# A change to a kernel

A Trainium2 kernel in raw Bass. Each change is traced through the code before it is run; then its result is given, and at the end why.

## The inputs

From the reference program:

~~~python
kernel_name = 'mk_perceiver_d1_seqx_r2_7d2ef6'
~~~

The reference program's inputs, by name, type and shape:

~~~text
x: float32 [8, 64, 512]
ctx_768: float32 [8, 1601, 384]
L0_xattn_Wq: float32 [512, 512]
L0_xattn_bq: float32 [512]
L0_xattn_Wk: float32 [512, 384]
L0_xattn_bk: float32 [512]
L0_xattn_Wv: float32 [512, 384]
L0_xattn_bv: float32 [512]
L0_xattn_Wo: float32 [512, 512]
L0_xattn_bo: float32 [512]
L0_attn_Wq: float32 [512, 512]
L0_attn_bq: float32 [512]
L0_attn_Wk: float32 [512, 512]
L0_attn_bk: float32 [512]
L0_attn_Wv: float32 [512, 512]
L0_attn_bv: float32 [512]
L0_attn_Wo: float32 [512, 512]
L0_attn_bo: float32 [512]
L0_ffn_Wg: float32 [8, 512]
L0_ffn_We: float32 [8, 512, 512]
L0_ffn_be: float32 [8, 512]
~~~

## The kernel

This version passes the check below. Parts that the changes do not touch are left out, as marked.

~~~python
from contextlib import ExitStack
import concourse.bass as bass
from concourse import mybir
ALU = mybir.AluOpType
ACT = mybir.ActivationFunctionType
AX = mybir.AxisListType
F32 = mybir.dt.float32
F16 = mybir.dt.float16
U32 = mybir.dt.uint32
P = 128
B, NQ, D = 8, 64, 512
NKV, DC = 1601, 384
H = 16
HD = D // H
E = 8
KD = D // P
KC = DC // P
NCH = 4
CH = -(-NKV // NCH)
NPAD = NCH * CH - NKV
TP = NCH * CH
NT = -(-NKV // P)
LAST = NKV - (NT - 1) * P
TT = B * NQ // P
NP = H // 2
RING = 4
WS = 16.0
SCALE = 1.0 / float(HD) ** 0.5
EPS = 1e-5
GROUPS = [(0, 4), (4, 4), (8, 4), (12, 1)]
VJOBS = [(0, 2), (2, 2), (4, 2), (6, 2), (8, 2), (10, 1), (11, 1), (12, 1)]
def perceiver_kernel(nc, x, ctxt, wq, wk, wv, wop, bq, bk, bvp, bo,
                     wq2, wk2, wv2, wo2, bq2, bk2, bv2, bo2, wg, we, be, consts, out):
    with ExitStack() as ctx:
        def sb(name, shape, dt=F32):
            return ctx.enter_context(nc.sbuf_tensor(name, shape, dt))
        def sem(name):
            return ctx.enter_context(nc.semaphore(name))
        banks = ctx.enter_context(nc.psum_tensor("banks", [P, NCH + RING, 512], F32))
        scores, ring = banks[:, 0:NCH, :], banks[:, NCH:, :]
        ctx_raw = sb("ctx_raw", [P, KC * TP])
        raw = ctx_raw[:].rearrange("p (k t) -> p k t", k=KC)
        ctx_hi = sb("ctx_hi", [P, 2, KC, TP], F16)
        ctx_lo = sb("ctx_lo", [P, 2, KC, TP], F16)
# ... lines 45 to 47 left out
        vx = kv_mem[:, 2 * kw:2 * (kw + vw)].bitcast(F16).rearrange("p (t g h f) -> p t g h f", t=NT, g=NP, h=2)
        wkv_hi = sb("wkv_hi", [P, 2, KC, D], F16)
        wkv_lo = sb("wkv_lo", [P, 2, KC, D], F16)
        qbd_hi = sb("qbd_hi", [P, B, KD, P], F16)
        qbd_lo = sb("qbd_lo", [P, B, KD, P], F16)
        qcur_hi = sb("qcur_hi", [P, 2, NP, P], F16)
        qcur_lo = sb("qcur_lo", [P, 2, NP, P], F16)
        probs = sb("probs", [P, TP])
# ... lines 56 to 58 left out
        xs = sb("xs", [P, TT, D])
        zt_hi = sb("zt_hi", [P, KD, TT * P], F16)
        zt_lo = sb("zt_lo", [P, KD, TT * P], F16)
        w_mem = sb("w_mem", [P, 2, KD, D], F16)
        wq_raw = kv_mem[:, 0:KD * D].rearrange("p (k n) -> p k n", k=KD)
        wk_raw = o_all[:].rearrange("p b n -> p (b n)")[:, 0:KC * D].rearrange("p (k n) -> p k n", k=KC)
        wv_raw = probs[:, 0:KC * D].rearrange("p (k n) -> p k n", k=KC)
        stages = [ctx_raw[:, i * KD * D:(i + 1) * KD * D].rearrange("p (k n) -> p k n", k=KD) for i in range(2)]
        def halves(mem):
            v = mem.rearrange("p (h k n) -> p h k n", h=2, k=KD)
            return v[:, 0], v[:, 1]
        def of_ctx(c, par):
            return halves(c[:, par].rearrange("p k t -> p (k t)")[:, 0:2 * KD * D])
        w_slots = [(w_mem[:, 0], w_mem[:, 1]), of_ctx(ctx_hi, 0), of_ctx(ctx_lo, 0), of_ctx(ctx_hi, 1), of_ctx(ctx_lo, 1)]
        e_slots = [halves(q[:].rearrange("p b c m -> p (b c m)")) for q in (qbd_hi, qbd_lo)]
        at = [0]
        def late(words):
            at[0] += words
            assert at[0] <= 2 * kw + 2 * vw
            return kv_mem[:, at[0] - words:at[0]]
# ... lines 79 to 91 left out
        be_sb = sb("be_sb", [E, D])
        wg_raw = sb("wg_raw", [P, KD, E])
        wg_hl = sb("wg_hl", [P, 2, KD, E], F16)
        lg = sb("lg", [P, 16, TT, E])
        m8 = sb("m8", [P, TT, 8])
        gate = sb("gate", [P, 8, TT])
        cwt = sb("cwt", [E, TT, P])
        bqk = sb("bqk", [P, 2, KD])
        braw = sb("braw", [P, 3, KD])
# ... lines 101 to 114 left out
        rinv = sb("rinv", [P, 2])
        o_low = sb("o_low", [P, 2 * HD])
        raw_in = [sem(f"raw_in{k}") for k in range(KC)]
        x_in, small_in, wq_in, wk_in, wv_in = (sem(n) for n in ("x_in", "small_in", "wq_in", "wk_in", "wv_in"))
        ctx_hi_ok, ctx_lo_ok = sem("ctx_hi_ok"), sem("ctx_lo_ok")
        w_hi_ok, w_lo_ok = sem("w_hi_ok"), sem("w_lo_ok")
        setup_ok = sem("setup_ok")
        half_ok = sem("half_ok")
        ln_step = sem("ln_step")
        rstd_ok = sem("rstd_ok")
        xn_ok = sem("xn_ok")
        ring_full, hi_ok, ring_free = sem("ring_full"), sem("hi_ok"), sem("ring_free")
        s_full, s_max, mx_ok, exp_ok = sem("s_full"), sem("s_max"), sem("mx_ok"), sem("exp_ok")
        o_low_ok = sem("o_low_ok")
        rs_ok, rinv_ok, q_ok = sem("rs_ok"), sem("rinv_ok"), sem("q_ok")
        PRE = TT + KD + 2 * NCH + len(VJOBS)
        PER_B = 8 * 9
        PRE_HI = PRE
        PER_B_HI = 8 * 8
        assert PRE % RING == 0 and PER_B % RING == 0
        def fillers(g):
            r = g % 4
            hf = 1 if g < 4 else 0
            jobs = [("k", 2 * hf + r // 2, 2 * (r % 2)), ("k", 2 * hf + r // 2, 2 * (r % 2) + 1)]
            return jobs + [("v", hf) + v for v in VJOBS[2 * r:2 * r + 2]]
        P3 = ((0, 0), (0, 1), (1, 0))
        st_in = [sem(f"st_in{i}") for i in range(2)]
        row_in = sem("row_in")
        wg_in = sem("wg_in")
        hi2_ok, lo2_ok = sem("hi2_ok"), sem("lo2_ok")
# ... lines 145 to 153 left out
        lg_full, gate_step, d_ok, e_ok, cw_ok, cwt_full, cwt_ok, be_full, be_ok = (
            sem(n) for n in ("lg_full", "gate_step", "d_ok", "e_ok", "cw_ok", "cwt_full", "cwt_ok", "be_full", "be_ok"))
        moe_full, acc_ok, out_ok = sem("moe_full"), sem("acc_ok"), sem("out_ok")
        WSTEPS = [0, 1, 2, 4, 5]
        NW = len(w_slots)
        ODD = 4
        def tail_sync(sp):
            for i, row in enumerate((bo, bk2, bv2, bo2)):
                sp.dma_start(rowb[:, i, :], row.to_broadcast([P, D])).then_inc(row_in, 16)
            sp.dma_start(be_sb[:], be).then_inc(row_in, 16)
            sp.dma_start(wg_raw[:], wg).then_inc(wg_in, 16)
            sp.wait_ge(ctx_lo_ok, B * KC)
            for i, w in enumerate((wop, wk2, wv2, wq2, wo2)):
                if i >= 2:
                    sp.wait_ge(lo2_ok, i - 1)
                sp.dma_start(stages[i % 2], w).then_inc(st_in[i % 2], 16)
            for i in range(NW, NW + 2):
                sp.wait_ge(lo2_ok, i - 1)
                sp.dma_start(stages[i % 2], we[i - NW]).then_inc(st_in[i % 2], 16)
            with sp.Fori(0, (E - 2) // 2) as j:
                for p in range(2):
                    sp.wait_ge(lo2_ok, j * 2 + (NW + 1 + p))
                    sp.dma_start(stages[(NW + p) % 2], we[bass.ds(j * 2 + (2 + p), 1)].rearrange("o p k n -> (o p) k n")).then_inc(st_in[(NW + p) % 2], 16)
            for t in range(TT):
                sp.wait_ge(acc_ok, E * TT + t + 1)
                sp.dma_start(out[t], xs[:, t, :]).then_inc(out_ok, 16)
            sp.wait_ge(out_ok, 16 * TT)
        def slot_of(i):
            return w_slots[i] if i < NW else e_slots[(i - NW) % 2]
        def weight_hi(act, i, landed):
            act.wait_ge(st_in[i % 2], landed)
            nc.scalar.mul(slot_of(i)[0], stages[i % 2], WS).then_inc(hi2_ok, 1)
        def weight_lo(dve, i, n):
            dve.wait_ge(hi2_ok, n)
            hi, lo = slot_of(i)
            nc.vector.scalar_tensor_tensor(lo, stages[i % 2], WS, hi, ALU.mult, ALU.subtract).then_inc(lo2_ok, 1)
# ... lines 190 to 200 left out
        def zt_by(w, t, bank, full):
            s = slice(t * P, (t + 1) * P)
            split_mm(banks[:, bank, :], [(zt_hi[:, k, s], zt_lo[:, k, s]) for k in range(KD)],
                     [(w[0][:, k, :], w[1][:, k, :]) for k in range(KD)]).then_inc(full, 1)
        def tail_tensor(pe):
# ... lines 206 to 270 left out
                pe.wait_ge(x_ok, 2 * TT)
                split_mm(banks[:, 0, t * E:(t + 1) * E], [(zt_hi[:, k, s], zt_lo[:, k, s]) for k in range(KD)],
                         [(wg_hl[:, 0, k, :], wg_hl[:, 1, k, :]) for k in range(KD)]).then_inc(lg_full, 1)
            pe.wait_ge(cw_ok, 1)
            for t in range(TT):
                mm = nc.tensor.transpose(banks[0:E, 1, t * P:(t + 1) * P], lg[:, 15, t, :], ident)
            mm.then_inc(cwt_full, 1)
            pe.wait_ge(cwt_ok, 1)
            pe.wait_ge(row_in, 16 * 5)
            for t in range(TT):
                nc.tensor.matmul(banks[:, ODD + t, :], cwt[:, t, :], be_sb[:], start=True, stop=True).then_inc(be_full, 1)
            with pe.Fori(0, E // 2) as j:
                for p in range(2):
                    pe.wait_ge(lo2_ok, j * 2 + (NW + 1 + p))
                    for t in range(TT):
                        pe.wait_ge(acc_ok, j * 8 + (4 * p + t + 1))
                        zt_by(e_slots[p], t, 4 * p + t, moe_full)
        def tail_scalar(act):
# ... lines 289 to 296 left out
            def zt_high(n, base):
                t = n % TT
                act.wait_ge(zt_full, n + 1)
                nc.scalar.copy(zt_hi[:, :, t * P:(t + 1) * P], banks[:, base + t, :].rearrange("p (k t) -> p k t", k=KD)).then_inc(zt_hi_ok, 1)
            for t in range(TT):
                zt_high(t, 0)
            for m in range(2 * TT):
                act.wait_ge(neg_ok, m + 1)
                nc.scalar.activation(exq[:, m % 2, :], neg[:, m % 2, :], ACT.Exp).then_inc(ex_ok, 1)
            for t in range(TT):
                zt_high(TT + t, ODD)
            for t in range(TT):
                zt_high(2 * TT + t, ODD)
            for i in range(NW, NW + 2):
                weight_hi(act, i, 16 * (i // 2 + 1))
            act.wait_ge(d_ok, 1)
            nc.scalar.activation(gate[:, 3, :], gate[:, 2, :], ACT.Exp).then_inc(e_ok, 1)
            act.wait_ge(cwt_full, 1)
            nc.scalar.copy(cwt[:], banks[0:E, 1, :].rearrange("e (t p) -> e t p", t=TT)).then_inc(cwt_ok, 1)
            with act.Fori(0, (E - 2) // 2) as j:
                for p in range(2):
# ... lines 318 to 321 left out
        def tail_vector(dve):
# ... lines 323 to 411 left out
            for t in range(TT):
                dve.wait_ge(zt_hi_ok, TT + t + 1)
                zt_low(dve, t, banks[:, ODD + t, :]).then_inc(zt_ok, 1)
            dve.wait_ge(xb_ok, 2)
            norm_all(2 * TT, 2 * TT, 0)
            for i in range(NW, NW + 2):
                weight_lo(dve, i, i + 1)
            gating(dve)
            for t in range(TT):
                dve.wait_ge(be_full, t + 1)
                nc.vector.tensor_tensor(xs[:, t, :], banks[:, ODD + t, :], xs[:, t, :], ALU.add).then_inc(acc_ok, 1)
            def add_expert(e, p, t):
                dve.wait_ge(moe_full, e * TT + (t + 1))
                dve.wait_ge(acc_ok, e * TT + (t + 1))
                nc.vector.scalar_tensor_tensor(xs[:, t, :], banks[:, 4 * p + t, :], lg[:, 14, t, bass.ds(e, 1)], xs[:, t, :],
                                               ALU.mult, ALU.add).then_inc(acc_ok, 1)
            with dve.Fori(0, (E - 2) // 2) as j:
                for p in range(2):
                    for t in range(TT):
                        add_expert(j * 2 + p, p, t)
                    weight_lo(dve, NW + 2 + p, j * 2 + (NW + 3 + p))
            for p in range(2):
                for t in range(TT):
                    add_expert(E - 2 + p, p, t)
        def gating(dve):
            steps = [0]
            def step(ins):
                steps[0] += 1
                ins.then_inc(gate_step, 1)
                dve.wait_ge(gate_step, steps[0])
            def wide(a):
                return a.unsqueeze(2).to_broadcast([P, TT, E])
            L, eq, key, one1, l2, eq2, key2, one2, c1, c2 = (lg[:, i, :, :] for i in range(10))
            cw, cws = lg[:, 15, :, :], lg[:, 14, :, :]
            first, second, delta, ex, den, w1, w2 = (gate[:, i, :] for i in range(7))
            revs = rev.unsqueeze(1).to_broadcast([P, TT, E])
            dve.wait_ge(lg_full, TT)
            step(nc.vector.tensor_scalar(L, banks[:, 0, 0:TT * E].rearrange("p (t e) -> p t e", t=TT), 1.0 / WS, None, ALU.mult))
            for t in range(TT):
                m = nc.vector.max(m8[:, t, :], L[:, t, :])
            step(m)
            m1, m2 = m8[:, :, 0:1].to_broadcast([P, TT, E]), m8[:, :, 1:2].to_broadcast([P, TT, E])
            nc.vector.tensor_tensor(delta, m8[:, :, 1], m8[:, :, 0], ALU.subtract).then_inc(d_ok, 1)
            step(nc.vector.tensor_tensor(eq, L, m1, ALU.is_equal))
            step(nc.vector.tensor_tensor(key, eq, revs, ALU.mult))
            step(nc.vector.tensor_reduce(first, key, AX.X, ALU.max))
            step(nc.vector.tensor_tensor(one1, key, wide(first), ALU.is_equal))
            step(nc.vector.scalar_tensor_tensor(l2, one1, -3e38, L, ALU.mult, ALU.add))
            step(nc.vector.tensor_tensor(eq2, l2, m2, ALU.is_equal))
            step(nc.vector.tensor_tensor(key2, eq2, revs, ALU.mult))
            step(nc.vector.tensor_reduce(second, key2, AX.X, ALU.max))
            step(nc.vector.tensor_tensor(one2, key2, wide(second), ALU.is_equal))
            dve.wait_ge(e_ok, 1)
            step(nc.vector.tensor_scalar(den, ex, 1.0, None, ALU.add))
            step(nc.vector.reciprocal(w1, den))
            step(nc.vector.tensor_tensor(w2, ex, w1, ALU.mult))
            nc.vector.tensor_tensor(c1, one1, wide(w1), ALU.mult)
            step(nc.vector.tensor_tensor(c2, one2, wide(w2), ALU.mult))
            nc.vector.tensor_tensor(cw, c1, c2, ALU.add).then_inc(cw_ok, 1)
            dve.wait_ge(cw_ok, 1)
            step(nc.vector.tensor_scalar(cws, cw, 1.0 / WS, None, ALU.mult))
        block = ctx.enter_context(nc.Block())
        @block.sync
        def _(sp):
            sp.dma_start(xs[:], x).then_inc(x_in, 16)
            sp.dma_start(cst[:], consts).then_inc(small_in, 16)
            sp.dma_start(braw[:, 0, :], bq).then_inc(small_in, 16)
            sp.dma_start(braw[:, 1, :], bk).then_inc(small_in, 16)
            sp.dma_start(braw[:, 2, :], bq2).then_inc(small_in, 16)
            sp.dma_start(bvr[:], bvp).then_inc(small_in, 16)
            sp.dma_start(wq_raw, wq).then_inc(wq_in, 16)
            sp.dma_start(wk_raw, wk).then_inc(wk_in, 16)
            for k in range(KC):
                sp.dma_start(raw[:, k, :], ctxt[0, :, k, :]).then_inc(raw_in[k], 16)
            sp.dma_start(wv_raw, wv).then_inc(wv_in, 16)
            with sp.Fori(1, B) as b:
                for k in range(KC):
                    sp.wait_ge(ctx_lo_ok, b * KC - KC + k + 1)
                    sp.dma_start(raw[:, k, :], ctxt[bass.ds(b, 1), :, k, :].rearrange("o p t -> (o p) t")).then_inc(raw_in[k], 16)
            tail_sync(sp)
        def split_lo(pool, k, par, n):
            pool.wait_ge(ctx_hi_ok, n)
            nc.gpsimd.tensor_tensor(ctx_lo[:, par, k, :], raw[:, k, :], ctx_hi[:, par, k, :],
                                    ALU.subtract).then_inc(ctx_lo_ok, 1)
        @block.gpsimd
        def _(pool):
            nc.gpsimd.memset(half[:], -0.5).then_inc(half_ok, 1)
            nc.gpsimd.memset(qbd_hi[:].bitcast(U32), 0).then_inc(setup_ok, 1)
            nc.gpsimd.memset(qbd_lo[:].bitcast(U32), 0).then_inc(setup_ok, 1)
            for t in range(TT):
                pool.wait_ge(ln_step, 3 * t + 3)
                if t == 0:
                    pool.wait_ge(half_ok, 1)
                nc.gpsimd.tensor_tensor(rstd[:, t:t + 1], veps[:, t:t + 1], half[:], ALU.pow).then_inc(rstd_ok, 1)
            for k in range(KC):
                split_lo(pool, k, 0, k + 1)
            with pool.Fori(0, TT - 1) as j:
                for par in (1, 0):
                    for k in range(KC):
                        split_lo(pool, k, par, j * (2 * KC) + (KC + (1 - par) * KC + k + 1))
            for k in range(KC):
                split_lo(pool, k, 1, (B - 1) * KC + k + 1)
            tail_pool(pool)
        def split_mm(dst, lhs, rhs, first=True, last=True):
            n = len(lhs) * 3
            i = 0
            for (lh, ll), (rh, rl) in zip(lhs, rhs):
                for a, b in P3:
                    mm = nc.tensor.matmul(dst, (lh, ll)[a], (rh, rl)[b],
                                          start=first and i == 0, stop=last and i == n - 1)
                    i += 1
            return mm
        def project(job, par, bank):
            if job[0] == "k":
                _, c, n = job
                t = slice(n * CH, (n + 1) * CH)
                return split_mm(ring[:, bank, 0:CH],
                                [(wkv_hi[:, 0, k, c * P:(c + 1) * P], wkv_lo[:, 0, k, c * P:(c + 1) * P]) for k in range(KC)],
                                [(ctx_hi[:, par, k, t], ctx_lo[:, par, k, t]) for k in range(KC)])
            _, hf, t0, nt = job
            f = slice(hf * 256, hf * 256 + 256)
            for i in range(nt):
                m = P if t0 + i < NT - 1 else LAST
                t = slice((t0 + i) * P, (t0 + i) * P + m)
                mm = split_mm(ring[0:m, bank, i * 256:(i + 1) * 256],
                              [(ctx_hi[:, par, k, t], ctx_lo[:, par, k, t]) for k in range(KC)],
                              [(wkv_hi[:, 1, k, f], wkv_lo[:, 1, k, f]) for k in range(KC)])
            return mm
        def pair_scores(g, par, n):
            for i, q in enumerate((qcur_hi, qcur_lo)):
                mm = nc.tensor.matmul(scores[:, n, 0:CH], q[:, par, g, :], kx[:, g, n * CH:(n + 1) * CH],
                                      start=i == 0, stop=i == 1)
            return mm
        @block.tensor
        def _(pe):
# ... lines 547 to 554 left out
            for c in range(KD):
                pe.wait_ge(ring_free, TT)
                split_mm(ring[:, n % RING, :],
                         [(w_mem[:, 0, k, c * P:(c + 1) * P], w_mem[:, 1, k, c * P:(c + 1) * P]) for k in range(KD)],
                         [(zt_hi[:, k, :], zt_lo[:, k, :]) for k in range(KD)]).then_inc(ring_full, 1)
                n += 1
            pe.wait_ge(ctx_lo_ok, KC)
            pe.wait_ge(w_lo_ok, 3)
            for g in range(4, 8):
                for job in fillers(g):
                    pe.wait_ge(ring_free, n - RING + 1)
                    project(job, 0, n % RING).then_inc(ring_full, 1)
                    n += 1
            pe.wait_ge(q_ok, 1)
            for m in range(NCH):
                mm = pair_scores(0, 0, m)
            mm.then_inc(s_full, 1)
            def batch(i, par, final):
                n0 = i * PER_B + PRE
                n = 0
                for g in range(NP):
                    nxt_par, nxt_g = (par, g + 1) if g < NP - 1 else (1 - par, 0)
                    more = not (final and g == NP - 1)
                    pe.wait_ge(exp_ok, i * NP + (g + 1))
                    if g == NP - 1 and more:
                        pe.wait_ge(q_ok, i + 2)
                    for m, (t0, nt) in enumerate(GROUPS):
                        pe.wait_ge(ring_free, n0 + (n - RING + 1))
                        for t in range(t0, t0 + nt):
                            w = P if t < NT - 1 else LAST
                            mm = nc.tensor.transpose(ring[0:w, n % RING, (t - t0) * P:(t - t0 + 1) * P],
                                                     probs[:, t * P:t * P + w], ident)
                        mm.then_inc(ring_full, 1)
                        n += 1
                        if more:
                            mm = pair_scores(nxt_g, nxt_par, m)
                    if more:
                        mm.then_inc(s_full, 1)
                    if not (final and g >= 4):
                        if g == 4:
                            pe.wait_ge(ctx_lo_ok, i * KC + 2 * KC)
                        for job in fillers(g):
                            pe.wait_ge(ring_free, n0 + (n - RING + 1))
                            project(job, par if g < 4 else 1 - par, n % RING).then_inc(ring_full, 1)
                            n += 1
                        t3 = n - 5
                    else:
                        t3 = n - 1
                    pe.wait_ge(ring_free, n0 + (t3 + 1))
                    pe.wait_ge(ring_free, n0 + (n - RING + 1))
                    for t in range(NT):
                        w = P if t < NT - 1 else LAST
                        for a, pt in enumerate((pt_hi, pt_lo)):
                            mm = nc.tensor.matmul(ring[:, n % RING, 0:P], pt[0:w, t, :],
                                                  vx[0:w, t, g, :, :].rearrange("p h f -> p (h f)"),
                                                  start=t == 0 and a == 0, stop=t == NT - 1 and a == 1)
                    mm.then_inc(ring_full, 1)
                    n += 1
                return n
# ... lines 614 to 631 left out
        def exponentials(act, par, n):
            act.wait_ge(s_max, n)
            nc.scalar.activation(probs[:].rearrange("p (a b) -> p a b", a=NCH), scores[:, :, 0:CH], ACT.Exp,
                                 bias=nmx[:, par:par + 1], scale=SCALE / (WS * WS),
                                 accum_out=psums[:, par:par + 1]).then_inc(exp_ok, 1)
        @block.scalar
        def _(act):
            for t in range(TT):
                act.wait_ge(ring_full, t + 1)
                nc.scalar.copy(zt_hi[:, :, t * P:(t + 1) * P], ring[:, t, :].rearrange("p (k t) -> p k t", k=KD)).then_inc(hi_ok, 1)
            n = TT
            act.wait_ge(setup_ok, 3)
            for c in range(KD):
                act.wait_ge(ring_full, n + 1)
                for h in range(4):
                    r = slice(32 * h, 32 * h + 32)
                    a = nc.scalar.activation(qbd_hi[r, :, c, 64 * (h % 2):64 * (h % 2) + 64],
                                             ring[r, n % RING, :].rearrange("p (b q) -> p b q", b=B),
                                             ACT.Identity, bias=bqk[r, 0, c:c + 1])
                a.then_inc(hi_ok, 1)
                n += 1
            for g in range(4, 8):
                for job in fillers(g):
                    act.wait_ge(ring_full, n + 1)
                    hi_job(job, n % RING).then_inc(hi_ok, 1)
                    n += 1
            exponentials(act, 0, 1)
            def batch(i, par, final):
                n0 = i * PER_B + PRE
                n = 0
                for g in range(NP):
                    for t0, nt in GROUPS:
                        act.wait_ge(ring_full, n0 + (n + 1))
                        w = P if t0 + nt < NT else LAST
                        nc.scalar.copy(pt_hi[0:w, t0:t0 + nt, :], ring[0:w, n % RING, 0:nt * P].rearrange("p (t q) -> p t q", t=nt)).then_inc(hi_ok, 1)
                        n += 1
                    jobs = [] if final and g >= 4 else fillers(g)
                    for m, job in enumerate(jobs):
                        act.wait_ge(ring_full, n0 + (n + 1))
                        hi_job(job, n % RING).then_inc(hi_ok, 1)
                        n += 1
                        if m == 0:
                            exponentials(act, (g + 1) % 2, i * NP + (g + 2))
                    if not jobs and g < NP - 1:
                        exponentials(act, (g + 1) % 2, i * NP + (g + 2))
                    n += 1
                    if final and g in WSTEPS:
                        w = WSTEPS.index(g)
                        weight_hi(act, w, 16 * (w // 2 + 1))
            with act.Fori(0, TT - 1) as j:
                for par in (0, 1):
                    batch(j * 2 + par, par, False)
            batch(B - 2, 0, False)
            batch(B - 1, 1, True)
            tail_scalar(act)
# ... lines 687 to 697 left out
            return nc.vector.tensor_tensor(vx[0:m, t0:t0 + nt, 4 * hf:4 * hf + 4, 1, :],
                                           ring[0:m, bank, 0:nt * 256].rearrange("p (t g f) -> p t g f", t=nt, g=4),
                                           vx[0:m, t0:t0 + nt, 4 * hf:4 * hf + 4, 0, :], ALU.subtract)
        def split_weight(dve, src, hi, lo, n):
            nc.vector.tensor_scalar(hi, src, WS, None, ALU.mult).then_inc(w_hi_ok, 1)
            dve.wait_ge(w_hi_ok, n + 1)
            nc.vector.scalar_tensor_tensor(lo, src, WS, hi, ALU.mult, ALU.subtract).then_inc(w_lo_ok, 1)
        def norm_stats(dve, t, n):
            nc.vector.bn_stats(stats[:, t, :], xs[:, t, :]).then_inc(ln_step, 1)
            dve.wait_ge(ln_step, 3 * n + 1)
            nc.vector.bn_aggr(mv[:, t, :], stats[:, t, :]).then_inc(ln_step, 1)
            dve.wait_ge(ln_step, 3 * n + 2)
            nc.vector.tensor_scalar(veps[:, t:t + 1], mv[:, t, 1:2], EPS, None, ALU.add).then_inc(ln_step, 1)
        def norm_rows(dve, t, n):
            dve.wait_ge(rstd_ok, n + 1)
            nc.vector.tensor_scalar(xn[:, t, :], xs[:, t, :], mv[:, t, 0:1], rstd[:, t:t + 1],
                                    ALU.subtract, ALU.mult).then_inc(xn_ok, 1)
        def zt_low(dve, t, bank):
            s = slice(t * P, (t + 1) * P)
            return nc.vector.tensor_tensor(zt_lo[:, :, s], bank.rearrange("p (k t) -> p k t", k=KD), zt_hi[:, :, s],
                                           ALU.subtract)
        def pair_max(dve, par, n):
            dve.wait_ge(s_full, n)
            nc.vector.tensor_reduce(mx[:, par:par + 1], scores[:, :, 0:CH], AX.XY, ALU.max).then_inc(mx_ok, 1)
            dve.wait_ge(mx_ok, n)
            nc.vector.tensor_scalar(nmx[:, par:par + 1], mx[:, par:par + 1], -SCALE / (WS * WS), None,
                                    ALU.mult).then_inc(s_max, 1)
        def pair_norm(dve, par, n):
            dve.wait_ge(exp_ok, n)
            nc.vector.scalar_tensor_tensor(rsum[:, par:par + 1], probs[:, NKV - 1:NKV], float(-NPAD),
                                           psums[:, par:par + 1], ALU.mult, ALU.add).then_inc(rs_ok, 1)
            dve.wait_ge(rs_ok, n)
            nc.vector.reciprocal(rinv[:, par:par + 1], rsum[:, par:par + 1]).then_inc(rinv_ok, 1)
        def place_queries(par, b):
            for cur, bd_all in ((qcur_hi, qbd_hi), (qcur_lo, qbd_lo)):
                for i in range(2):
                    for o in range(2):
                        d = nc.vector.tensor_copy(cur[64 * o:64 * o + 64, par:par + 1, i::2, :],
                                                  bd_all[64 * i:64 * i + 64, bass.ds(b, 1), :, :])
            return d
        def ctx_high(dve, k, par, landed):
            dve.wait_ge(raw_in[k], landed)
            nc.vector.tensor_copy(ctx_hi[:, par, k, :], raw[:, k, :]).then_inc(ctx_hi_ok, 1)
        @block.vector
        def _(dve):
            dve.wait_ge(x_in, 16)
            for t in range(TT):
                norm_stats(dve, t, t)
            dve.wait_ge(small_in, 16 * 5)
            nc.vector.tensor_scalar(bvs[:], bvr[:], WS, None, ALU.mult)
            nc.vector.tensor_scalar(bqk[:], braw[:, 0:2, :], WS, None, ALU.mult).then_inc(setup_ok, 1)
            dve.wait_ge(wq_in, 16)
            split_weight(dve, wq_raw, w_mem[:, 0], w_mem[:, 1], 0)
            for t in range(TT):
                norm_rows(dve, t, t)
            for t in range(TT):
                dve.wait_ge(hi_ok, t + 1)
                zt_low(dve, t, ring[:, t, :]).then_inc(ring_free, 1)
            dve.wait_ge(wk_in, 16)
            split_weight(dve, wk_raw, wkv_hi[:, 0], wkv_lo[:, 0], 1)
            for k in range(KC):
                ctx_high(dve, k, 0, 16)
            dve.wait_ge(wv_in, 16)
            split_weight(dve, wv_raw, wkv_hi[:, 1], wkv_lo[:, 1], 2)
            dve.wait_ge(setup_ok, 3)
            n = TT
            for c in range(KD):
                dve.wait_ge(hi_ok, n + 1)
                for h in range(4):
                    r = slice(32 * h, 32 * h + 32)
                    col = slice(64 * (h % 2), 64 * (h % 2) + 64)
                    v = nc.vector.scalar_tensor_tensor(qbd_lo[r, :, c, col], ring[r, n % RING, :].rearrange("p (b q) -> p b q", b=B),
                                                       bqk[r, 0, c:c + 1], qbd_hi[r, :, c, col], ALU.add, ALU.subtract)
                v.then_inc(ring_free, 1)
                n += 1
            dve.wait_ge(ring_free, n)
            place_queries(0, 0).then_inc(q_ok, 1)
            for g in range(4, 8):
                for job in fillers(g):
                    dve.wait_ge(hi_ok, n + 1)
                    lo_job(job, n % RING).then_inc(ring_free, 1)
                    n += 1
            pair_max(dve, 0, 1)
            pair_norm(dve, 0, 1)
            def batch(i, par, final):
                n0, h0 = i * PER_B + PRE, i * PER_B_HI + PRE
                n = h = 0
                for g in range(NP):
                    for t0, nt in GROUPS:
                        dve.wait_ge(hi_ok, h0 + (h + 1))
                        w = P if t0 + nt < NT else LAST
                        nc.vector.tensor_tensor(pt_lo[0:w, t0:t0 + nt, :], ring[0:w, n % RING, 0:nt * P].rearrange("p (t q) -> p t q", t=nt),
                                                pt_hi[0:w, t0:t0 + nt, :], ALU.subtract).then_inc(ring_free, 1)
                        n, h = n + 1, h + 1
                    if not (final and g == NP - 1):
                        pair_max(dve, (g + 1) % 2, i * NP + (g + 2))
                    jobs = [] if final and g >= 4 else fillers(g)
                    for m, job in enumerate(jobs):
                        dve.wait_ge(hi_ok, h0 + (h + 1))
                        lo_job(job, n % RING).then_inc(ring_free, 1)
                        n, h = n + 1, h + 1
                        if m == 2:
                            pair_norm(dve, (g + 1) % 2, i * NP + (g + 2))
                    if not jobs and not (final and g == NP - 1):
                        pair_norm(dve, (g + 1) % 2, i * NP + (g + 2))
                    if g < KC and not final:
                        ctx_high(dve, g, 1 - par, i * 16 + 32)
                    if g == 4 and not final:
                        place_queries(1 - par, i + 1).then_inc(q_ok, 1)
                    if final and g in WSTEPS:
                        w = WSTEPS.index(g)
                        weight_lo(dve, w, w + 1)
                    if final and g == 6:
                        dve.wait_ge(wg_in, 16)
                        nc.vector.tensor_scalar(wg_hl[:, 0], wg_raw[:], WS, None, ALU.mult).then_inc(wg_ok, 1)
                        dve.wait_ge(wg_ok, 1)
                        nc.vector.scalar_tensor_tensor(wg_hl[:, 1], wg_raw[:], WS, wg_hl[:, 0], ALU.mult, ALU.subtract).then_inc(wg_ok, 1)
                        dve.wait_ge(row_in, 16 * 5)
                        for t in range(TT):
                            d = nc.vector.tensor_tensor(xs[:, t, :], xs[:, t, :], rowb[:, 0, :], ALU.add)
                        d.then_inc(xb_ok, 1)
                    dve.wait_ge(ring_full, n0 + (n + 1))
                    dve.wait_ge(rinv_ok, i * NP + (g + 1))
                    nc.vector.tensor_scalar(o_low[:], ring[:, n % RING, 64:128], rinv[:, g % 2:g % 2 + 1], None,
                                            ALU.mult).then_inc(o_low_ok, 1)
                    dve.wait_ge(o_low_ok, i * NP + (g + 1))
                    for s in range(2):
                        r, f = slice(64 * s, 64 * s + 64), slice(HD * s, HD * s + HD)
                        v = nc.vector.scalar_tensor_tensor(o_all[r, bass.ds(i, 1), g * HD:(g + 1) * HD],
                                                           ring[r, n % RING, f].unsqueeze(1), rinv[r, g % 2:g % 2 + 1],
                                                           o_low[r, f].unsqueeze(1), ALU.mult, ALU.add)
                    v.then_inc(ring_free, 1)
                    n += 1
# ... lines 831 to 836 left out
_INS = ["x", "ctxt", "wq", "wk", "wv", "wop", "bq", "bk", "bvp", "bo",
        "wq2", "wk2", "wv2", "wo2", "bq2", "bk2", "bv2", "bo2", "wg", "we", "be", "consts"]
def kernel(**inputs):
# ... lines 840 to 846 left out
    def columns(b):
        return b.reshape(-1, P).T
    def pairs(w):
        return w.reshape(2, 4, 2, HD, -1).transpose(1, 3, 0, 2, 4).reshape(P, 2, 2, -1)
# ... lines 851 to 853 left out
    consts = np.concatenate([np.eye(P, dtype=np.float32),
                             (grid[:, None] // HD == grid[None, :] // HD).astype(np.float32),
                             np.tile(np.arange(E, 0, -1, dtype=np.float32), (P, 1))], axis=1)
# ... lines 857 to 869 left out
    for name in _INS:
        v = np.ascontiguousarray(laid[name])
        arrays[f"in_{name}"] = v
        args.append(nc.dram_tensor(f"in_{name}", v.shape, mybir.dt.from_np(v.dtype), kind="ExternalInput").ap())
    args.append(nc.dram_tensor("out_x", (TT, P, D), F32, kind="ExternalOutput").ap())
# ... lines 875 to 878 left out
~~~

## The check

Each version is built for the chip and then run in the instruction-level simulator with its race detector on. The run must end, and the outputs must be finite and agree with the reference within bounds. A version can fail by a data race, a semaphore race, a deadlock, NaN or inf, wrong values, a read of memory that it has not written, or a refusal by the build. The simulator fills memory that was never written with NaN and refuses most reads of bytes that still belong to an earlier tile.

## Change 1, to the kernel above

~~~diff
--- before.py
+++ after.py
@@ -48,8 +48,8 @@
         vx = kv_mem[:, 2 * kw:2 * (kw + vw)].bitcast(F16).rearrange("p (t g h f) -> p t g h f", t=NT, g=NP, h=2)
         wkv_hi = sb("wkv_hi", [P, 2, KC, D], F16)
         wkv_lo = sb("wkv_lo", [P, 2, KC, D], F16)
-        qbd_hi = sb("qbd_hi", [P, B, KD, P], F16)
-        qbd_lo = sb("qbd_lo", [P, B, KD, P], F16)
+        q_all = sb("q_all", [P, 2, KD, TT * P], F16)
+        e_mem = sb("e_mem", [P, 2, KD, D], F16)
         qcur_hi = sb("qcur_hi", [P, 2, NP, P], F16)
         qcur_lo = sb("qcur_lo", [P, 2, NP, P], F16)
         probs = sb("probs", [P, TP])
@@ -70,7 +70,7 @@
         def of_ctx(c, par):
             return halves(c[:, par].rearrange("p k t -> p (k t)")[:, 0:2 * KD * D])
         w_slots = [(w_mem[:, 0], w_mem[:, 1]), of_ctx(ctx_hi, 0), of_ctx(ctx_lo, 0), of_ctx(ctx_hi, 1), of_ctx(ctx_lo, 1)]
-        e_slots = [halves(q[:].rearrange("p b c m -> p (b c m)")) for q in (qbd_hi, qbd_lo)]
+        e_slots = [(m[:, 0], m[:, 1]) for m in (q_all, e_mem)]
         at = [0]
         def late(words):
             at[0] += words
@@ -115,11 +115,12 @@
         rinv = sb("rinv", [P, 2])
         o_low = sb("o_low", [P, 2 * HD])
         raw_in = [sem(f"raw_in{k}") for k in range(KC)]
-        x_in, small_in, wq_in, wk_in, wv_in = (sem(n) for n in ("x_in", "small_in", "wq_in", "wk_in", "wv_in"))
+        x_in = [sem(f"x_in{t}") for t in range(TT)]
+        small_in, wq_in, wk_in, wv_in = (sem(n) for n in ("small_in", "wq_in", "wk_in", "wv_in"))
         ctx_hi_ok, ctx_lo_ok = sem("ctx_hi_ok"), sem("ctx_lo_ok")
         w_hi_ok, w_lo_ok = sem("w_hi_ok"), sem("w_lo_ok")
         setup_ok = sem("setup_ok")
-        half_ok = sem("half_ok")
+        half_ok, bias_ok = sem("half_ok"), sem("bias_ok")
         ln_step = sem("ln_step")
         rstd_ok = sem("rstd_ok")
         xn_ok = sem("xn_ok")
@@ -154,7 +155,7 @@
         lg_full, gate_step, d_ok, e_ok, cw_ok, cwt_full, cwt_ok, be_full, be_ok = (
             sem(n) for n in ("lg_full", "gate_step", "d_ok", "e_ok", "cw_ok", "cwt_full", "cwt_ok", "be_full", "be_ok"))
         moe_full, acc_ok, out_ok = sem("moe_full"), sem("acc_ok"), sem("out_ok")
-        WSTEPS = [0, 1, 2, 4, 5]
+        WSTEPS = {0: [0], 1: [1], 2: [2], 4: [3], 5: [4], 6: [5], 7: [6]}
         NW = len(w_slots)
         ODD = 4
         def tail_sync(sp):
@@ -271,15 +272,22 @@
                 pe.wait_ge(x_ok, 2 * TT)
                 split_mm(banks[:, 0, t * E:(t + 1) * E], [(zt_hi[:, k, s], zt_lo[:, k, s]) for k in range(KD)],
                          [(wg_hl[:, 0, k, :], wg_hl[:, 1, k, :]) for k in range(KD)]).then_inc(lg_full, 1)
+            pe.wait_ge(lo2_ok, NW + 1)
+            for t in range(TT):
+                zt_by(e_slots[0], t, ODD + t, moe_full)
             pe.wait_ge(cw_ok, 1)
             for t in range(TT):
                 mm = nc.tensor.transpose(banks[0:E, 1, t * P:(t + 1) * P], lg[:, 15, t, :], ident)
             mm.then_inc(cwt_full, 1)
+            pe.wait_ge(row_in, 16 * 5)
+            pe.wait_ge(lo2_ok, NW + 2)
             pe.wait_ge(cwt_ok, 1)
-            pe.wait_ge(row_in, 16 * 5)
-            for t in range(TT):
-                nc.tensor.matmul(banks[:, ODD + t, :], cwt[:, t, :], be_sb[:], start=True, stop=True).then_inc(be_full, 1)
-            with pe.Fori(0, E // 2) as j:
+            for t in (0, 1, 2, 3):
+                nc.tensor.matmul(banks[:, t, :], cwt[:, t, :], be_sb[:], start=True, stop=True).then_inc(be_full, 1)
+            for t in range(TT):
+                pe.wait_ge(acc_ok, TT + t + 1)
+                zt_by(e_slots[1], t, ODD + t, moe_full)
+            with pe.Fori(1, E // 2) as j:
                 for p in range(2):
                     pe.wait_ge(lo2_ok, j * 2 + (NW + 1 + p))
                     for t in range(TT):
@@ -307,8 +315,6 @@
                 zt_high(TT + t, ODD)
             for t in range(TT):
                 zt_high(2 * TT + t, ODD)
-            for i in range(NW, NW + 2):
-                weight_hi(act, i, 16 * (i // 2 + 1))
             act.wait_ge(d_ok, 1)
             nc.scalar.activation(gate[:, 3, :], gate[:, 2, :], ACT.Exp).then_inc(e_ok, 1)
             act.wait_ge(cwt_full, 1)
@@ -414,25 +420,32 @@
                 zt_low(dve, t, banks[:, ODD + t, :]).then_inc(zt_ok, 1)
             dve.wait_ge(xb_ok, 2)
             norm_all(2 * TT, 2 * TT, 0)
-            for i in range(NW, NW + 2):
-                weight_lo(dve, i, i + 1)
             gating(dve)
             for t in range(TT):
+                dve.wait_ge(moe_full, t + 1)
+                nc.vector.scalar_tensor_tensor(xs[:, t, :], banks[:, ODD + t, :], lg[:, 14, t, 0:1], xs[:, t, :],
+                                               ALU.mult, ALU.add).then_inc(acc_ok, 1)
+            for t in range(TT):
                 dve.wait_ge(be_full, t + 1)
-                nc.vector.tensor_tensor(xs[:, t, :], banks[:, ODD + t, :], xs[:, t, :], ALU.add).then_inc(acc_ok, 1)
-            def add_expert(e, p, t):
+                dve.wait_ge(acc_ok, t + 1)
+                nc.vector.tensor_tensor(xs[:, t, :], banks[:, t, :], xs[:, t, :], ALU.add).then_inc(acc_ok, 1)
+            def add_expert(e, bank, t):
                 dve.wait_ge(moe_full, e * TT + (t + 1))
                 dve.wait_ge(acc_ok, e * TT + (t + 1))
-                nc.vector.scalar_tensor_tensor(xs[:, t, :], banks[:, 4 * p + t, :], lg[:, 14, t, bass.ds(e, 1)], xs[:, t, :],
+                nc.vector.scalar_tensor_tensor(xs[:, t, :], banks[:, bank + t, :], lg[:, 14, t, bass.ds(e, 1)], xs[:, t, :],
                                                ALU.mult, ALU.add).then_inc(acc_ok, 1)
-            with dve.Fori(0, (E - 2) // 2) as j:
+            weight_lo(dve, NW + 2, NW + 3)
+            for t in range(TT):
+                add_expert(1, ODD, t)
+            weight_lo(dve, NW + 3, NW + 4)
+            with dve.Fori(1, E // 2 - 1) as j:
                 for p in range(2):
                     for t in range(TT):
-                        add_expert(j * 2 + p, p, t)
+                        add_expert(j * 2 + p, 4 * p, t)
                     weight_lo(dve, NW + 2 + p, j * 2 + (NW + 3 + p))
             for p in range(2):
                 for t in range(TT):
-                    add_expert(E - 2 + p, p, t)
+                    add_expert(E - 2 + p, 4 * p, t)
         def gating(dve):
             steps = [0]
             def step(ins):
@@ -471,9 +484,16 @@
             dve.wait_ge(cw_ok, 1)
             step(nc.vector.tensor_scalar(cws, cw, 1.0 / WS, None, ALU.mult))
         block = ctx.enter_context(nc.Block())
+        def first_high(act, landed, src, parts):
+            act.wait_ge(landed, 16)
+            nc.scalar.mul(parts[0], src, WS).then_inc(w_hi_ok, 1)
+        def first_low(dve, src, parts, n):
+            dve.wait_ge(w_hi_ok, n + 1)
+            nc.vector.scalar_tensor_tensor(parts[1], src, WS, parts[0], ALU.mult, ALU.subtract).then_inc(w_lo_ok, 1)
         @block.sync
         def _(sp):
-            sp.dma_start(xs[:], x).then_inc(x_in, 16)
+            for t in range(TT):
+                sp.dma_start(xs[:, t, :], x[:, t, :]).then_inc(x_in[t], 16)
             sp.dma_start(cst[:], consts).then_inc(small_in, 16)
             sp.dma_start(braw[:, 0, :], bq).then_inc(small_in, 16)
             sp.dma_start(braw[:, 1, :], bk).then_inc(small_in, 16)
@@ -496,14 +516,14 @@
         @block.gpsimd
         def _(pool):
             nc.gpsimd.memset(half[:], -0.5).then_inc(half_ok, 1)
-            nc.gpsimd.memset(qbd_hi[:].bitcast(U32), 0).then_inc(setup_ok, 1)
-            nc.gpsimd.memset(qbd_lo[:].bitcast(U32), 0).then_inc(setup_ok, 1)
+            nc.gpsimd.memset(qcur_hi[:].bitcast(U32), 0).then_inc(setup_ok, 1)
+            nc.gpsimd.memset(qcur_lo[:].bitcast(U32), 0).then_inc(setup_ok, 1)
             for t in range(TT):
                 pool.wait_ge(ln_step, 3 * t + 3)
                 if t == 0:
                     pool.wait_ge(half_ok, 1)
                 nc.gpsimd.tensor_tensor(rstd[:, t:t + 1], veps[:, t:t + 1], half[:], ALU.pow).then_inc(rstd_ok, 1)
-            for k in range(KC):
+            for k in range(1, KC):
                 split_lo(pool, k, 0, k + 1)
             with pool.Fori(0, TT - 1) as j:
                 for par in (1, 0):
@@ -559,16 +579,20 @@
                          [(zt_hi[:, k, :], zt_lo[:, k, :]) for k in range(KD)]).then_inc(ring_full, 1)
                 n += 1
             pe.wait_ge(ctx_lo_ok, KC)
-            pe.wait_ge(w_lo_ok, 3)
+            pe.wait_ge(w_lo_ok, 2)
             for g in range(4, 8):
+                if g == 7:
+                    pe.wait_ge(q_ok, 1)
+                    pe.wait_ge(ring_free, n - 4)
+                    for m in range(NCH):
+                        mm = pair_scores(0, 0, m)
+                    mm.then_inc(s_full, 1)
                 for job in fillers(g):
+                    if g == 4 and job[0] == "v":
+                        pe.wait_ge(w_lo_ok, 3)
                     pe.wait_ge(ring_free, n - RING + 1)
                     project(job, 0, n % RING).then_inc(ring_full, 1)
                     n += 1
-            pe.wait_ge(q_ok, 1)
-            for m in range(NCH):
-                mm = pair_scores(0, 0, m)
-            mm.then_inc(s_full, 1)
             def batch(i, par, final):
                 n0 = i * PER_B + PRE
                 n = 0
@@ -637,25 +661,29 @@
         @block.scalar
         def _(act):
             for t in range(TT):
+                if t == 2:
+                    first_high(act, wq_in, wq_raw, (w_mem[:, 0], w_mem[:, 1]))
                 act.wait_ge(ring_full, t + 1)
                 nc.scalar.copy(zt_hi[:, :, t * P:(t + 1) * P], ring[:, t, :].rearrange("p (k t) -> p k t", k=KD)).then_inc(hi_ok, 1)
             n = TT
-            act.wait_ge(setup_ok, 3)
+            act.wait_ge(bias_ok, 1)
+            first_high(act, wk_in, wk_raw, (wkv_hi[:, 0], wkv_lo[:, 0]))
             for c in range(KD):
+                if c:
+                    act.wait_ge(raw_in[c - 1], 16)
+                    nc.scalar.copy(ctx_hi[:, 0, c - 1, :], raw[:, c - 1, :]).then_inc(ctx_hi_ok, 1)
                 act.wait_ge(ring_full, n + 1)
-                for h in range(4):
-                    r = slice(32 * h, 32 * h + 32)
-                    a = nc.scalar.activation(qbd_hi[r, :, c, 64 * (h % 2):64 * (h % 2) + 64],
-                                             ring[r, n % RING, :].rearrange("p (b q) -> p b q", b=B),
-                                             ACT.Identity, bias=bqk[r, 0, c:c + 1])
-                a.then_inc(hi_ok, 1)
+                nc.scalar.activation(q_all[:, 0, c, :], ring[:, n % RING, :], ACT.Identity,
+                                     bias=bqk[:, 0, c:c + 1]).then_inc(hi_ok, 1)
                 n += 1
+            first_high(act, wv_in, wv_raw, (wkv_hi[:, 1], wkv_lo[:, 1]))
             for g in range(4, 8):
+                if g == 7:
+                    exponentials(act, 0, 1)
                 for job in fillers(g):
                     act.wait_ge(ring_full, n + 1)
                     hi_job(job, n % RING).then_inc(hi_ok, 1)
                     n += 1
-            exponentials(act, 0, 1)
             def batch(i, par, final):
                 n0 = i * PER_B + PRE
                 n = 0
@@ -675,8 +703,7 @@
                     if not jobs and g < NP - 1:
                         exponentials(act, (g + 1) % 2, i * NP + (g + 2))
                     n += 1
-                    if final and g in WSTEPS:
-                        w = WSTEPS.index(g)
+                    for w in WSTEPS.get(g, ()) if final else ():
                         weight_hi(act, w, 16 * (w // 2 + 1))
             with act.Fori(0, TT - 1) as j:
                 for par in (0, 1):
@@ -698,10 +725,6 @@
             return nc.vector.tensor_tensor(vx[0:m, t0:t0 + nt, 4 * hf:4 * hf + 4, 1, :],
                                            ring[0:m, bank, 0:nt * 256].rearrange("p (t g f) -> p t g f", t=nt, g=4),
                                            vx[0:m, t0:t0 + nt, 4 * hf:4 * hf + 4, 0, :], ALU.subtract)
-        def split_weight(dve, src, hi, lo, n):
-            nc.vector.tensor_scalar(hi, src, WS, None, ALU.mult).then_inc(w_hi_ok, 1)
-            dve.wait_ge(w_hi_ok, n + 1)
-            nc.vector.scalar_tensor_tensor(lo, src, WS, hi, ALU.mult, ALU.subtract).then_inc(w_lo_ok, 1)
         def norm_stats(dve, t, n):
             nc.vector.bn_stats(stats[:, t, :], xs[:, t, :]).then_inc(ln_step, 1)
             dve.wait_ge(ln_step, 3 * n + 1)
@@ -729,55 +752,53 @@
             dve.wait_ge(rs_ok, n)
             nc.vector.reciprocal(rinv[:, par:par + 1], rsum[:, par:par + 1]).then_inc(rinv_ok, 1)
         def place_queries(par, b):
-            for cur, bd_all in ((qcur_hi, qbd_hi), (qcur_lo, qbd_lo)):
+            for part, cur in enumerate((qcur_hi, qcur_lo)):
                 for i in range(2):
-                    for o in range(2):
-                        d = nc.vector.tensor_copy(cur[64 * o:64 * o + 64, par:par + 1, i::2, :],
-                                                  bd_all[64 * i:64 * i + 64, bass.ds(b, 1), :, :])
+                    for h in range(2):
+                        for o in range(2):
+                            r, w = 64 * i + HD * h, 64 * o + HD * h
+                            d = nc.vector.tensor_copy(cur[w:w + HD, par:par + 1, i::2, 64 * h:64 * h + 64].rearrange("p o c q -> p (o c) q"),
+                                                      q_all[r:r + HD, part, :, bass.ds(b * NQ, NQ)])
             return d
         def ctx_high(dve, k, par, landed):
             dve.wait_ge(raw_in[k], landed)
             nc.vector.tensor_copy(ctx_hi[:, par, k, :], raw[:, k, :]).then_inc(ctx_hi_ok, 1)
         @block.vector
         def _(dve):
-            dve.wait_ge(x_in, 16)
-            for t in range(TT):
-                norm_stats(dve, t, t)
+            for t in range(TT + 1):
+                if t < TT:
+                    dve.wait_ge(x_in[t], 16)
+                    norm_stats(dve, t, t)
+                if t:
+                    norm_rows(dve, t - 1, t - 1)
             dve.wait_ge(small_in, 16 * 5)
             nc.vector.tensor_scalar(bvs[:], bvr[:], WS, None, ALU.mult)
-            nc.vector.tensor_scalar(bqk[:], braw[:, 0:2, :], WS, None, ALU.mult).then_inc(setup_ok, 1)
-            dve.wait_ge(wq_in, 16)
-            split_weight(dve, wq_raw, w_mem[:, 0], w_mem[:, 1], 0)
-            for t in range(TT):
-                norm_rows(dve, t, t)
+            nc.vector.tensor_scalar(bqk[:], braw[:, 0:2, :], WS, None, ALU.mult).then_inc(bias_ok, 1)
+            first_low(dve, wq_raw, (w_mem[:, 0], w_mem[:, 1]), 0)
             for t in range(TT):
                 dve.wait_ge(hi_ok, t + 1)
                 zt_low(dve, t, ring[:, t, :]).then_inc(ring_free, 1)
-            dve.wait_ge(wk_in, 16)
-            split_weight(dve, wk_raw, wkv_hi[:, 0], wkv_lo[:, 0], 1)
-            for k in range(KC):
-                ctx_high(dve, k, 0, 16)
-            dve.wait_ge(wv_in, 16)
-            split_weight(dve, wv_raw, wkv_hi[:, 1], wkv_lo[:, 1], 2)
-            dve.wait_ge(setup_ok, 3)
+            first_low(dve, wk_raw, (wkv_hi[:, 0], wkv_lo[:, 0]), 1)
+            dve.wait_ge(ctx_hi_ok, 1)
+            nc.vector.tensor_tensor(ctx_lo[:, 0, 0, :], raw[:, 0, :], ctx_hi[:, 0, 0, :], ALU.subtract).then_inc(ctx_lo_ok, 1)
+            first_low(dve, wv_raw, (wkv_hi[:, 1], wkv_lo[:, 1]), 2)
+            dve.wait_ge(bias_ok, 1)
+            dve.wait_ge(setup_ok, 2)
             n = TT
             for c in range(KD):
                 dve.wait_ge(hi_ok, n + 1)
-                for h in range(4):
-                    r = slice(32 * h, 32 * h + 32)
-                    col = slice(64 * (h % 2), 64 * (h % 2) + 64)
-                    v = nc.vector.scalar_tensor_tensor(qbd_lo[r, :, c, col], ring[r, n % RING, :].rearrange("p (b q) -> p b q", b=B),
-                                                       bqk[r, 0, c:c + 1], qbd_hi[r, :, c, col], ALU.add, ALU.subtract)
-                v.then_inc(ring_free, 1)
+                nc.vector.scalar_tensor_tensor(q_all[:, 1, c, :], ring[:, n % RING, :], bqk[:, 0, c:c + 1],
+                                               q_all[:, 0, c, :], ALU.add, ALU.subtract).then_inc(ring_free, 1)
                 n += 1
             dve.wait_ge(ring_free, n)
             place_queries(0, 0).then_inc(q_ok, 1)
             for g in range(4, 8):
+                if g == 7:
+                    pair_max(dve, 0, 1)
                 for job in fillers(g):
                     dve.wait_ge(hi_ok, n + 1)
                     lo_job(job, n % RING).then_inc(ring_free, 1)
                     n += 1
-            pair_max(dve, 0, 1)
             pair_norm(dve, 0, 1)
             def batch(i, par, final):
                 n0, h0 = i * PER_B + PRE, i * PER_B_HI + PRE
@@ -804,8 +825,7 @@
                         ctx_high(dve, g, 1 - par, i * 16 + 32)
                     if g == 4 and not final:
                         place_queries(1 - par, i + 1).then_inc(q_ok, 1)
-                    if final and g in WSTEPS:
-                        w = WSTEPS.index(g)
+                    for w in WSTEPS.get(g, ()) if final else ():
                         weight_lo(dve, w, w + 1)
                     if final and g == 6:
                         dve.wait_ge(wg_in, 16)
~~~

### Trace

1. Hunks in order.
 - `qbd_hi/lo` become `q_all` [P,2,4,512] and `e_mem`; `e_slots` are rebuilt on them.
 - `x_in` becomes four semaphores; `bias_ok` is new.
 - `WSTEPS` gains weights 5 and 6.
 - PE tail: expert 0 in banks 4-7 before the gate, bias in banks 0-3, expert 1 peeled, Fori from 1.
 - ACT tail loses two `weight_hi`; the DVE tail is reordered to match.
 - `first_high`/`first_low` put the weight hi halves on ACT.
 - x is loaded per tile.
 - Pool memsets `qcur_*`, and `split_lo` for batch 0 starts at k=1.
 - PE moves the first scores to g=7; ACT moves `exponentials` there and makes batch 0's `ctx_hi`.
 - `split_weight` goes; `place_queries` copies 32-row blocks; the DVE start is reordered and writes `ctx_lo[:, 0, 0, :]`.

2. x loading. `wait_ge(x_in[t], 16)` matches one DMA per semaphore. `norm_rows(t-1)` follows `norm_stats(t)`; it waits `rstd_ok` t, which Pool gives after `ln_step` 3(t-1)+3. Pool needs nothing later from DVE, so there is no cycle.

3. Weights. ACT at t=2 waits `wq_in`, writes `w_mem[:, 0]`, and `w_hi_ok`=1. DVE's `first_low(...,0)` waits 1, the next 2, then 3; only ACT increments, in its order. `wq_raw` lies in `kv_mem`, which the K jobs overwrite: PE waits `w_lo_ok` 2 before them, so the wq reads are over. `wv_raw` lies in `probs`: PE waits `w_lo_ok` 3 at the first "v" job, before the scores that lead to `exponentials`. Closed.

4. Is the start a cycle? ACT needs `bias_ok` (DVE, after `small_in`), `wk_in`, then `ring_full` 5. PE's four Q jobs need `ring_free` 4, from DVE's `zt_low`, which comes after `first_low(0)`. ACT then needs only `raw_in[0..2]` and `ring_full` 6..8. DVE waits `w_hi_ok` 2, `ctx_hi_ok` 1 and `w_hi_ok` 3, all given by ACT with no further DVE help. Sync issues these loads without a wait. No deadlock.

5. Queries. `setup_ok` now gets 2, both from Pool, and DVE waits 2. `q_all[:, 0]` is covered by `hi_ok`, `q_all[:, 1]` by `ring_free` n=8. For i=1, h=1, o=0 the source is rows 96..127 and the target rows 32..63, columns 64..127; both shapes are [32,4,64]. The off blocks stay zero from the memset. The values match the old block layout.

6. Early scores. At g=7, n=4+4+12=20, so `ring_free` 16 covers the jobs of g=4 and 5. Those K jobs are c=0, n=0..3. Pair 0 should need only these; the `kx` writers are left out. ACT and DVE both sit at g=7 before their fillers: `s_full` 1, `mx_ok`, `s_max` 1, `exp_ok` 1. No circular wait.

7. Context split for batch 0. ACT raises `ctx_hi_ok` to 1, 2, 3 for chunks 0, 1, 2. Pool does chunks 1 and 2, waiting 2 and 3, and increments `ctx_lo_ok` by one each. DVE now does chunk 0: `nc.vector.tensor_tensor(ctx_lo[:, 0, 0, :], raw[:, 0, :], ...).then_inc(ctx_lo_ok, 1)`. The total is 3, so PE's `wait_ge(ctx_lo_ok, KC)` is sound.

8. Does every wait on `ctx_lo_ok` ask for a total? Sync at b=1: `sp.wait_ge(ctx_lo_ok, b * KC - KC + k + 1)` gives 1, 2, 3 for k=0, 1, 2. At k=0 the value 1 must mean that chunk 0 is no longer read, because the next line loads batch 1 into `raw[:, 0, :]`. Formerly Pool alone incremented, chunk 0 first. Now 1 can come from Pool's chunk 1.

9. Is Pool's chunk 1 ordered behind DVE's chunk 0? Pool waits `ctx_hi_ok` 2, given by ACT at c=2, which does not wait for DVE's chunk 0. DVE must first finish `first_low` for wk. The two engines have separate queues, and the Trainium skill's overview says that engines run in parallel and meet only through semaphores; none lies here. So Pool's increment may meet the wait while DVE has not read `raw[:, 0, :]`, and the DMA would then overwrite it. On a schedule where DVE is first, the wait is still one that either increment can meet. For k=1, value 2 implies that chunk 1 is done, and value 3 is the full total. For b=2 and later, all values exceed 3 and come from Pool after PE has passed `KC`. The fault is confined to the first wait.

10. Does another wait on Sync hold that DMA? Before the Fori, Sync issues loads without waits, so `ctx_lo_ok` is the only guard. The fault stands.

11. `ctx_hi_ok`: ACT gives 1..3; DVE's first `ctx_high` is in batch 0, after PE's `KC` wait and several hops. Intermediate values are unambiguous.

12. Tail weights. Weight 5 waits `st_in[1]` 48, whose DMA needs `lo2_ok` 4, from DVE at g=4; weight 6 needs 5, from g=5. `q_all` was last read by `place_queries` in batch 6, ordered through `q_ok` and PE. Closed.

13. Tail banks. Bias uses banks 0-3: logits in bank 0 are read before `cw_ok`, and bank 1 before `cwt_ok`. Expert 1 in bank 4+t waits `acc_ok` 4+t+1, past expert 0's read. DVE counts: acc 1..4 expert 0, 5..8 bias, 9..12 expert 1; Fori j=1 on PE waits 8+4p+t+1. The last is 36, as Sync expects. `weight_lo` counts 8, 9, then 10..13. The ACT Fori is partly left out.

14. The forecast: the split of batch 0's `ctx_lo` over two engines leaves Sync's wait for 1 open to either increment. This is present whatever the timing; the overwrite of `raw` is its consequence and depends on the schedule. A semaphore race is expected first, a data race on `raw[:, 0, :]` next.

Verdict before the run: it fails with a semaphore race (chance of passing: 8 in 100).

### Result

The version failed with a semaphore race.

~~~text
SemaphoreRace: Pool (I-170) increments semaphore 112:ctx_lo_ok from 1 to 2 and is not ordered after SP (I-8182)'s wait for it >= 1, which can be met by DVE (I-5902) (incremented it to 1) and also by this update: on hardware the wait may pass after either.
~~~

## Trying a fix

Steps 8 and 9 found this fault: DVE (I-5902) brings `ctx_lo_ok` to 1, and Pool (I-170) brings it to 2, unordered with SP (I-8182)'s wait for 1. Pool must start chunk 1 only after DVE's count.

~~~diff
--- before.py
+++ after.py
@@ -524,4 +524,5 @@
                     pool.wait_ge(half_ok, 1)
                 nc.gpsimd.tensor_tensor(rstd[:, t:t + 1], veps[:, t:t + 1], half[:], ALU.pow).then_inc(rstd_ok, 1)
+            pool.wait_ge(ctx_lo_ok, 1)
             for k in range(1, KC):
                 split_lo(pool, k, 0, k + 1)
~~~

Pool's increments now come after DVE's, which is the one that SP's wait for 1 counts, so that wait means that chunk 0 has been read. Totals stay 3. DVE needs only ACT's `w_hi_ok` 2 and `ctx_hi_ok` 1 before that increment, and Pool's `rstd` work is already issued, so no circular wait appears. The remaining risk is a second fault in the reordered tail, where some lines are left out. Chance of passing: 86 in 100.

The patched version passed the check.

The run confirms that the check's race is gone. The patch was not run on a chip, but it cures the fault: DVE's increment is now always the first. It gives up overlap of Pool's chunk 1 with DVE's chunk 0. The forecast's "DVE needs only" is too narrow: DVE first passes `rstd_ok`, `hi_ok` and load waits. None of them needs `ctx_lo_ok`, so no circular wait follows. PE's first lines, which lead to `hi_ok`, are left out; for them this rests on the run, which ended. The try's "Pool must start chunk 1 only after DVE's count" is stricter than the rule: only Pool's increment has to be ordered, after DVE's or after SP's wait.

## Why change 1 failed

An increment that a wait for at least a count did not count is safe when it is ordered after that wait, or after the increments that the wait counted. Before the change Pool alone incremented, chunk 0 first, so every increment followed the ones counted.

A chip could be harmed: the overview of the Trainium skill has engines meeting only through semaphores, so the early release in step 9 was possible. That overwrite was not run.

The trace in hindsight. The forecast was right, and steps 8 and 9 decided it. The result shows the order that step 9 takes second, DVE first and then Pool.

Step 9's "The fault is confined to the first wait" holds for the data only. Sync's wait for 2 could also be met by Pool's two increments, with DVE's ordered after neither; chunk 1 is done in either case, so that reload is harmless. The patched version settles both waits.

Step 4 leaves out one load in "ACT then needs only": `w_hi_ok` 3 also follows ACT's wait for `wv_in`. Sync issues that load without a wait too, so no cycle follows. Steps 6 and 13 rested partly on left-out lines, as they say; the patched version leaves those lines alone and passes.

To carry over. When part of a loop moves to another engine but keeps incrementing the same semaphore, check each wait for an intermediate value: if unordered increments can both meet it, the value no longer says which piece is done.
